# A change to a kernel

A Trainium2 kernel in raw Bass. Each change is traced through the code before it is run; then its result is given, and at the end why.

## The inputs

From the reference program:

~~~python
kernel_name = 'mk_gnn_preln_d2_gnn_r64_a1a65b'
~~~

The reference program's inputs, by name, type and shape:

~~~text
x: float32 [50000, 96]
src: int32 [12500]
dst: int32 [12500]
edge_attr_96: float32 [12500, 96]
L0_gnn_weight: float32 [3, 96, 96]
L0_gnn_w_ih: float32 [288, 96]
L0_gnn_w_hh: float32 [288, 96]
L0_gnn_b_ih: float32 [288]
L0_gnn_b_hh: float32 [288]
L1_gnn_Wq: float32 [96, 96]
L1_gnn_bq: float32 [96]
L1_gnn_Wk: float32 [96, 96]
L1_gnn_bk: float32 [96]
L1_gnn_We: float32 [96, 96]
L1_gnn_be: float32 [96]
L1_gnn_Wv: float32 [96, 96]
L1_gnn_bv: float32 [96]
~~~

## The kernel

This version passes the check below. Parts that the changes do not touch are left out, as marked.

~~~python
import numpy as np
import concourse.bass as bass
from concourse import mybir
from contextlib import ExitStack, contextmanager
N_NODES = 50000
N_EDGES = 12500
C = 96
ROUNDS = 3
HEADS = 8
HEAD_DIM = C // HEADS
P = 128
J = 3
U = P * J
# ... lines 14 to 16 left out
EDGE_UNITS = -(-N_EDGES // U)
E_TILES = EDGE_UNITS * J
# ... lines 19 to 22 left out
RANK_TILES = 100
# ... lines 24 to 28 left out
RING = 8
# ... lines 30 to 32 left out
ACTF = mybir.ActivationFunctionType
AXX = mybir.AxisListType.X
def wait(eng, sem, value):
    if isinstance(value, int) and value <= 0:
        return
    eng.wait_ge(sem, value)
# ... lines 39 to 52 left out
def exists(i, k, units):
    return not isinstance(i, int) or 0 <= RING * i + k < units
def build(nc, x, src_col, dst_col, dst_next_col, dst_tile, dst_tile_before, dst_back, dst_back_after, src_tab, rank_tab,
# ... lines 56 to 62 left out
    def dense_rows(table, first=0):
        def rows(i, k, w):
            u = RING * i + k
            start = LAST_DENSE_ROW if isinstance(u, int) and first + u == DENSE_UNITS - 1 else (first + u) * U
            return table[bass.ds(start, w * U), :].rearrange("(w p j) c -> p w (j c)", p=P, j=J)
        return rows
# ... lines 69 to 74 left out
    with ExitStack() as ctx:
        def sb(name, shape, dt=F32, stack=ctx):
            return stack.enter_context(nc.sbuf_tensor(name, shape, dt))
        def sem(name, stack=None):
            if stack is None:
                return ctx.enter_context(nc.semaphore(name))
            handle = nc.alloc_semaphore(name=name)
            taken.append(handle)
            return handle
# ... lines 84 to 98 left out
        src_idx = sb("src_idx", [P, E_TILES], I32)
# ... lines 100 to 105 left out
        tile_bias = sb("tile_bias", [RANK_TILES, 1])
        unit_column = sb("unit_column", [RANK_COLS + 1, 2 * EDGE_UNITS - 1])
        backwards = sb("backwards", [P, P])
        runs_back, rows_back = sb("runs_back", [E_TILES, P]), sb("rows_back", [E_TILES, P])
# ... lines 110 to 116 stand in the diff
        out_scattered = sem("out_scattered")
        ALL_TILES = 16 * E_TILES
        def unit_of(buf, u):
            return buf[:, bass.ds(u * J, J)]
        def gather(dest, table, idx, done, done_of=None):
            for t in range(E_TILES):
                yield lambda t=t: nc.gpsimd.indirect_dma_start(dest[:, t] if len(dest.shape) == 3 else dest[:, t:t + 1], None, table, bass.IndirectOffsetOnAxis(ap=idx[:, t:t + 1], axis=0)
                                             ).then_inc(done_of[t] if done_of else done, 16)
        with phase() as st:
            w_t_sb = sb("w_t_sb", [C, ROUNDS, C], stack=st)
            w_ih_sb = sb("w_ih_sb", [C, G3], stack=st)
            b_ih_at = sb("b_ih_at", [C + 1, G3], stack=st)
            dst_next = sb("dst_next", [P, E_TILES], I32, stack=st)
            runs_on = sb("runs_on", [P, E_TILES], stack=st)
# ... lines 131 to 136 left out
            loaded, tabs_loaded, q_made, q_stored = (sem(n, st) for n in ("loaded", "tabs_loaded", "q_made", "q_stored"))
            ones_set, ident_set, column_set, numbered = (sem(n, st) for n in ("ones_set", "ident_set", "column_set", "numbered"))
            step_made, goes_made, goes_stored, back_made = (sem(n, st) for n in ("step_made", "goes_made", "goes_stored", "back_made"))
            fused, fused_out, idx_step = sem("fused", st), sem("fused_out", st), sem("idx_step", st)
# ... lines 141 to 143 left out
            def _(sp):
                for dest, source in ((tab[:], rank_tab), (tab_before[:], rank_tab_before), (src_q[:], src_tab), (tile_dst[:], dst_tile),
                                     (tile_dst_before[:], dst_tile_before), (back_dst[:], dst_back), (back_dst_after[:], dst_back_after)):
                    sp.dma_start(dest, source).then_inc(tabs_loaded, 16)
# ... lines 148 to 153 left out
                ):
                    sp.dma_start(dest, source).then_inc(loaded, 16)
# ... lines 156 to 191 left out
            def _(dve):
# ... lines 193 to 199 left out
                nc.vector.tensor_scalar(tile_step[:, 0:RANK_COLS], tile_step[:, 0:RANK_COLS], 128.0, None, ALU.mult).then_inc(step_made, 1)
                nc.vector.tensor_scalar(tile_step[:, RANK_COLS:], tile_step[:, RANK_COLS:], 0.5, None, ALU.mult).then_inc(step_made, 1)
                dve.wait_ge(numbered, 1)
                dve.wait_ge(back_made, 1)
                nc.vector.tensor_tensor(rows_kept[:], runs_back[:], row_number[:], ALU.mult).then_inc(back_made, 1)
# ... lines 205 to 222 left out
        def stats_to_moments(dve, s, m, step, done):
            nc.vector.tensor_tensor(m[:, MEAN], s[:, :, 1], s[:, :, 4], ALU.add).then_inc(step, 1)
            nc.vector.tensor_tensor(m[:, DELTA], s[:, :, 1], s[:, :, 4], ALU.subtract).then_inc(step, 1)
            nc.vector.tensor_tensor(m[:, VAR], s[:, :, 2], s[:, :, 5], ALU.add).then_inc(step, 1)
            dve.wait_ge(step, done + 3)
            nc.vector.tensor_tensor(m[:, DELTA], m[:, DELTA], m[:, DELTA], ALU.mult).then_inc(step, 1)
            nc.vector.tensor_scalar(m[:, VAR], m[:, VAR], 1.0 / C, EPS, ALU.mult, ALU.add).then_inc(step, 1)
            dve.wait_ge(step, done + 5)
            nc.vector.scalar_tensor_tensor(out=m[:, VAR], in0=m[:, DELTA], scalar=0.25, in1=m[:, VAR],
# ... lines 232 to 253 stand in the diff
            order = [sb(f"order{k}", [RANK_COLS + 1, U], stack=st) for k in range(2)]
            counts = sb("counts", [EDGE_UNITS, U], stack=st)
            found, low, mid, high, place, column = (sb(n, [P, E_TILES], I32, stack=st) for n in ("found", "low", "mid", "high", "place", "column"))
            rows_found, is_dst = (sb(n, [P, E_TILES], stack=st) for n in ("rows_found", "is_dst"))
            apart = [st.enter_context(nc.psum_tensor(f"apart{k}", [P, 512], F32)) for k in range(2)]
            count, small, turned_counts = (st.enter_context(nc.psum_tensor(n, [P, 512], F32)) for n in ("count", "small", "turned_counts"))
            q_loaded = [sem(f"q_loaded{k}", st) for k in range(ASK_RING)]
            side_ones, sided, parted, ordered, counted, decoded, counts_out, counts_turned = (
                sem(n, st) for n in ("side_ones", "sided", "parted", "ordered", "counted", "decoded", "counts_out", "counts_turned"))
            last_back, last_final = (sb(n, [E_TILES, P], stack=st) for n in ("last_back", "last_final"))
            whole_run, carry_in = (sb(n, [E_TILES, 1], stack=st) for n in ("whole_run", "carry_in"))
            tile_ends, carries, one = sb("tile_ends", [1, 2 * E_TILES], stack=st), sb("carries", [1, E_TILES + 1], stack=st), sb("one", [1, 1], stack=st)
            flipped = sb("flipped", [P, E_TILES], stack=st)
            back_step, back_turned = sem("back_step", st), sem("back_turned", st)
            e_t = [sb(f"e_t{k}", [C + 1, U], stack=st) for k in range(E_RING)]
            e_out = [sb(f"e_out{k}", [P, J * C], stack=st) for k in range(E_RING)]
            e_ps = [st.enter_context(nc.psum_tensor(f"e_ps{k}", [P, 512], F32)) for k in range(2)]
            e_loaded = [sem(f"e_loaded{k}", st) for k in range(E_RING)]
            e_stored = [sem(f"e_stored{k}", st) for k in range(E_RING)]
            e_projected, e_copied = sem("e_projected", st), sem("e_copied", st)
            block = st.enter_context(nc.Block())
            @block.sync
            def _(sp):
# ... lines 277 to 283 stand in the diff
                        sp.dma_start(query[slot][:], cols.partition_broadcast(RANK_TILES)).then_inc(q_loaded[slot], 16)
                        sp.dma_start(side[slot][Q_ROW:Q_ROW + 1, :], cols).then_inc(q_loaded[slot], 16)
                for u in range(0, RING, 2):
                    load(u)
# ... lines 288 to 299 stand in the diff
                def compare(v):
                    pe.wait_ge(sided, v + 1)
                    wait(pe, ordered, v - 1)
                    nc.tensor.matmul(apart[v % 2][0:RANK_COLS + 1, 0:U], tile_step[:], side[v % ASK_RING][:], start=True, stop=True).then_inc(parted, 1)
                def add_up(v):
                    pe.wait_ge(ordered, v + 1)
                    nc.tensor.matmul(count[0:EDGE_UNITS, 0:U], unit_column[:, EDGE_UNITS - 1 - v:2 * EDGE_UNITS - 1 - v], order[v % 2][:],
# ... lines 307 to 313 stand in the diff
                pe.wait_ge(side_ones, 1)
                for v in range(EDGE_UNITS):
                    compare(v)
                    project(v)
# ... lines 318 to 339 left out
            def _(dve):
# ... lines 341 to 345 left out
                last.then_inc(e_copied, 1)
                nc.vector.memset(one[:], 1.0)
                nc.vector.memset(carries[:], 0.0)
                nc.vector.tensor_tensor_scan(last_back[:], runs_back[:], rows_back[:], 0.0, op0=ALU.mult, op1=ALU.add).then_inc(back_step, 1)
                nc.vector.tensor_reduce(whole_run[:], runs_back[:], axis=AXX, op=ALU.min).then_inc(back_step, 1)
                def carry_over_tiles():
# ... lines 352 to 354 left out
                    nc.vector.tensor_tensor_scan(carries[:, 1:], tile_ends[:, E_TILES:], tile_ends[:, 0:E_TILES], 0.0,
                                                 op0=ALU.mult, op1=ALU.add).then_inc(back_step, 1)
                def scan_with_carry():
# ... lines 358 to 360 left out
                    nc.vector.tensor_tensor_scan(last_final[:], runs_back[:], rows_back[:], carry_in[:], op0=ALU.mult, op1=ALU.add
                                                 ).then_inc(back_step, 1)
                def flip_tiles():
                    dve.wait_ge(back_turned, 3)
                    nc.vector.tensor_copy(flipped[:], small[:, 0:E_TILES]).then_inc(back_step, 1)
                def flip_rows():
                    dve.wait_ge(back_turned, 4)
# ... lines 368 to 377 stand in the diff
                        dve.wait_ge(parted, v + 1)
                        wait(dve, counted, v - 1)
# ... lines 380 to 385 stand in the diff
                    dve.wait_ge(counted, EDGE_UNITS)
                    nc.vector.tensor_scalar(counts[:], count[0:EDGE_UNITS, 0:U], float(RANK_COLS), None, ALU.add).then_inc(counts_out, 1)
                    dve.wait_ge(counts_turned, 1)
                    nc.vector.tensor_copy(found[:].rearrange("p (v j) -> p j v", j=J), turned_counts[:, 0:E_TILES].rearrange("p (j v) -> p j v", j=J)
# ... lines 390 to 396 left out
                    nc.vector.scalar_tensor_tensor(out=place[:], in0=high[:], scalar=float(RANK_COLS), in1=low[:], op0=ALU.mult, op1=ALU.add
                                                   ).then_inc(decoded, 1)
                    dve.wait_ge(decoded, 6)
                    nc.vector.tensor_scalar(place[:], place[:], float(-RANK_COLS - 1), None, ALU.add).then_inc(decoded, 1)
# ... lines 401 to 410 left out
                    nc.vector.tensor_tensor(rows_found[:], rows_found[:], is_dst[:], ALU.mult).then_inc(decoded, 1)
                    dve.wait_ge(decoded, 12)
                    nc.vector.tensor_tensor(src_row[:], rows_found[:], src_idx[:], ALU.add).then_inc(decoded, 1)
                decode_ranks()
                dve.wait_ge(x_rooted, 1)
                nc.vector.reciprocal(x_moment[:, RSTD], x_moment[:, DELTA]).then_inc(x_scaled, 1)
                nc.vector.tensor_scalar(x_moment[:, MEAN], x_moment[:, MEAN], 0.5, None, ALU.mult).then_inc(x_scaled, 1)
                dve.wait_ge(x_scaled, 2)
                nc.vector.scalar_tensor_tensor(out=x_moment[:, SHIFT], in0=x_moment[:, MEAN], scalar=-1.0, in1=x_moment[:, RSTD],
                                               op0=ALU.mult, op1=ALU.mult).then_inc(x_scaled, 1)
# ... lines 421 to 424 left out
            def _(act):
                def load_edges(v):
                    if v < EDGE_UNITS:
                        act.dma_start(e_t[v % E_RING][0:C, :], edge_t[:, v * U:(v + 1) * U]).then_inc(e_loaded[v % E_RING], 16)
                def edges_out(v):
                    act.wait_ge(e_projected, v + 1)
                    wait(act, e_stored[v % E_RING], 16 * (v // E_RING))
                    nc.scalar.copy(e_out[v % E_RING][:], e_ps[v % 2][:, 0:J * C]).then_inc(e_copied, 1)
                    load_edges(v + E_RING)
                    act.wait_ge(e_copied, v + 2)
                    act.dma_start(e_rows[v * P:(v + 1) * P, :], e_out[v % E_RING][:]).then_inc(e_stored[v % E_RING], 16)
# ... lines 436 to 447 stand in the diff
                    act.wait_ge(e_stored[k], 16 * E_SLOTS[k])
            @block.gpsimd
            def _(pool):
                for task in list(pool_round1(pool))[:BESIDE_MOMENTS]:
                    task()
        def gru_phase(name, units, h_source, h_dests, moment=None, fused_w=None, x_source=None, pool_work=None, overlaps=False,
                      edge_norm=False, x_here=None):
            edge, norm = fused_w is not None, moment is not None
            add_input = x_source is not None or x_here is not None
            with phase() as st:
                def ring(what, cols=C):
                    return sb(f"{name}_{what}", [P, RING, J, cols], stack=st)
                def pair_sem(what):
                    return [sem(f"{name}_{what}{k}", st) for k in range(0, RING, 2)]
                h_in = ring("h_in")
# ... lines 463 to 465 left out
                h_t = [sb(f"{name}_h_t{k}", [C + 1, U], stack=st) for k in range(2)]
                if edge:
                    v_in = ring("v_in")
                    v = ring("v_normed") if edge_norm else v_in
                    goes_on = sb(f"{name}_goes_on", [C, RING, U], stack=st)
                    agg_t = [sb(f"{name}_agg_t{k}", [C + 1, U], stack=st) for k in range(2)]
                gates = [st.enter_context(nc.psum_tensor(f"{name}_gates{k}", [P, J, 512], F32)) for k in range(2)]
                turn = st.enter_context(nc.psum_tensor(f"{name}_turn", [P, 512], F32))
                agg_ps = st.enter_context(nc.psum_tensor(f"{name}_agg_ps", [P, 512], F32))
                in_loaded, x_loaded, stored = (pair_sem(s) for s in ("in_loaded", "x_loaded", "stored"))
                turned, h_t_ready, gates_done, rz_ready = (sem(f"{name}_{s}", st) for s in ("turned", "h_t_ready", "gates_done", "rz_ready"))
                mul_done, pre_ready, n_ready, diff_done, zdiff_done, blended = (
                    sem(f"{name}_{s}", st) for s in ("mul_done", "pre_ready", "n_ready", "diff_done", "zdiff_done", "blended"))
                summed, carried, normed_act, normed_dve = (
                    sem(f"{name}_{s}", st) for s in ("summed", "carried", "normed_act", "normed_dve"))
# ... lines 481 to 487 stand in the diff
                def flat(buf, k, w):
                    return buf[:, k:k + w].rearrange("p w j c -> p w (j c)")
                def flat_all(buf, k, w):
                    return buf[:, k:k + w].rearrange("p w j c -> p (w j c)") if edge else flat(buf, k, w)
# ... lines 492 to 494 left out
                def _(sp):
                    def load(i, k):
                        if not exists(i, k, units):
                            return
                        done, w = in_loaded[k // 2], width(i, k, units)
                        sp.dma_start(flat_all(h_in, k, w), h_source(i, k, w)).then_inc(done, 16)
                        if edge:
                            sp.dma_start(flat_all(v_in, k, w), src_h[:, bass.ds((RING * i + k) * J, w * J), :].rearrange("p t c -> p (t c)")
                                         ).then_inc(done, 16)
                            sp.dma_start(goes_on[:, k:k + w].rearrange("p w e -> p (w e)"),
                                         goes_on_row[0:1, bass.ds((RING * i + k) * U, w * U)].partition_broadcast(C)).then_inc(done, 16)
                    def load_x(i, k):
                        if x_source is not None and exists(i, k, units):
                            w = width(i, k, units)
                            sp.dma_start(flat_all(x_in, k, w), x_source(i, k, w)).then_inc(x_loaded[k // 2], 16)
                    def store(i, k):
# ... lines 511 to 515 left out
                        for dest in h_dests:
                            sp.dma_start(dest(i, k, w), flat_all(h_new, k, w)).then_inc(stored[k // 2], 16)
# ... lines 518 to 521 left out
                    def body(i, k):
# ... lines 523 to 525 left out
                        if exists(*prev, units):
                            refill = (prev[0] + 1, prev[1])
                            if x_source is not None and exists(*refill, units):
                                sp.wait_ge(n_and_x, RING * prev[0] + prev[1] + 2)
                                load_x(*refill)
                            store(*prev)
                        if exists(i + 1, k, units):
                            u = RING * i + k
                            if norm:
                                sp.wait_ge(normed_act, u + 2)
# ... lines 536 to 541 stand in the diff
                                if edge:
                                    sp.wait_ge(carried, u + 2)
                            load(i + 1, k)
                    each_unit(sp, units, body)
                    end = units - 1 - (units - 1) % 2
# ... lines 547 to 551 left out
                def _(pool):
                    for task in pool_work(pool) if pool_work is not None else ():
                        task()
                @block.tensor
                def _(pe):
                    def turn_unit(i, k):
                        u = RING * i + k
                        if norm:
# ... lines 560 to 572 stand in the diff
                    turn_unit(0, 0)
                    pe.wait_ge(ones_ready, 1)
                    def body(i, k):
                        u, par = RING * i + k, k % 2
                        pe.wait_ge(h_t_ready, u + 1)
                        if edge:
                            pe.wait_ge(carried, u + 1)
                        nxt = ahead(i, k, 1)
                        if exists(*nxt, units):
                            turn_unit(*nxt)
                        wait(pe, pre_ready if edge else mul_done, u - 1)
                        for j in range(J):
                            last = nc.tensor.matmul(gates[par][:, j, 0:G3], h_t[par][:, P * j:P * (j + 1)], w_h[:],
                                                    start=True, stop=True)
                            if edge:
                                last = nc.tensor.matmul(gates[par][:, j, C:C + G3], agg_t[par][:, P * j:P * (j + 1)],
                                                        fused_w[:], start=False, stop=True, skip_group_check=True)
                        last.then_inc(gates_done, 1)
                    each_unit(pe, units, body)
                @block.scalar
                def _(act):
# ... lines 594 to 600 stand in the diff
                        nc.scalar.activation(n[:, k:k + w], pre_n[:, k:k + w], ACTF.Tanh).then_inc(n_ready, w)
                    def norm_rows(i, k):
                        u = RING * i + k
                        act.wait_ge(in_loaded[k // 2], IN * (i + 1))
                        wait(act, diff_done, u - RING + 1)
                        shift, rstd = unit_of(moment[:, SHIFT], u), unit_of(moment[:, RSTD], u)
                        for j in range(dve_tiles(k), J):
                            last = nc.scalar.activation(h[:, k, j:j + 1, :], h_in[:, k, j:j + 1, :], ACTF.Identity,
                                                        bias=shift[:, j:j + 1], scale=rstd[:, j:j + 1])
                        last.then_inc(normed_act, 1)
                    def norm_edges(i, k):
# ... lines 612 to 622 stand in the diff
                        for k in range(NORM_AHEAD):
                            norm_out(0, k)
                    turned_out(0, 0)
                    def body(i, k):
                        u = RING * i + k
                        nxt = ahead(i, k, 1)
                        if exists(*nxt, units):
                            turned_out(*nxt)
                        act.wait_ge(gates_done, u + 1)
                        wait(act, zdiff_done, u - RING + 1)
                        nc.scalar.activation(rz[:, k], gates[k % 2][:, :, C:G3], ACTF.Sigmoid).then_inc(rz_ready, 1)
                        prev = ahead(i, k, -2 - TANH_STEP)
                        if k % 2 == TANH_STEP and exists(*prev, units):
# ... lines 636 to 645 left out
                def _(dve):
                    for par in range(2):
                        last = nc.vector.memset(h_t[par][C:C + 1, :], 1.0)
                        if edge:
# ... lines 650 to 655 left out
                    def norm_dve(i, k):
                        u = RING * i + k
                        dve.wait_ge(in_loaded[k // 2], IN * (i + 1))
                        wait(dve, diff_done, u - RING + 1)
                        mean, rstd = unit_of(moment[:, MEAN], u), unit_of(moment[:, RSTD], u)
                        for j in range(dve_tiles(k)):
# ... lines 662 to 667 stand in the diff
                        dve.wait_ge(summed, u + 1)
                        wait(dve, carried, u)
                        wait(dve, gates_done, u - 1)
                        nc.vector.tensor_tensor_scan(agg_t[par][0:C, :], goes_on[:, k, :], agg_ps[0:C, 0:U], agg_t[1 - par][0:C, U - 1:U],
                                                     op0=ALU.mult, op1=ALU.add).then_inc(carried, 1)
                        yield
                    def multiply(i, k):
                        u = RING * i + k
                        dve.wait_ge(rz_ready, u + 1)
                        wait(dve, n_ready, u - RING + 1)
                        nc.vector.tensor_tensor(pre_n[:, k], gates[k % 2][:, :, 0:C], rz[:, k, :, 0:C], ALU.mult).then_inc(mul_done, 1)
                    def add_edges(i, k):
                        u = RING * i + k
                        dve.wait_ge(mul_done, u + 1)
                        nc.vector.tensor_tensor(pre_n[:, k], gates[k % 2][:, :, G3:G3 + C], pre_n[:, k], ALU.add).then_inc(pre_ready, 1)
                    def add_bias(i, k):
                        u, w = RING * i + k, width(i, k, units)
                        dve.wait_ge(mul_done, u + w)
                        pre = pre_n[:, k:k + w].rearrange("p w j c -> p (w j) c")
                        nc.vector.tensor_tensor(pre, b_in[:, 0:w * J, :], pre, ALU.add).then_inc(pre_ready, w)
                    def take_diff(i, k):
# ... lines 689 to 695 stand in the diff
                            nc.vector.tensor_tensor(out_, h_, n_, ALU.subtract).then_inc(diff_done, w)
                    def scale_diff(i, k):
                        u, w = RING * i + k, width(i, k, units)
                        dve.wait_ge(diff_done, u + w)
                        z = rz[:, k:k + w, :, C:2 * C]
                        nc.vector.tensor_tensor(diff[:, k:k + w], z, diff[:, k:k + w], ALU.mult).then_inc(zdiff_done, w)
                    def add_x(i, k):
                        u, w = RING * i + k, width(i, k, units)
                        if x_here is not None:
                            n_ = n[:, k:k + w].rearrange("p w j c -> p (w j) c")
                            nc.vector.tensor_tensor(n_, x_here[:, bass.ds(u * J, w * J), :], n_, ALU.add).then_inc(n_and_x, w)
                            return
                        dve.wait_ge(x_loaded[k // 2], 16 * (i + 1))
                        nc.vector.tensor_tensor(n[:, k:k + w], x_in[:, k:k + w], n[:, k:k + w], ALU.add).then_inc(n_and_x, w)
                    def blend(i, k):
                        u, w = RING * i + k, width(i, k, units)
                        dve.wait_ge(zdiff_done, u + w)
                        if add_input:
# ... lines 714 to 722 stand in the diff
                    def body(i, k):
                        nxt, later = ahead(i, k, 1), ahead(i, k, NORM_AHEAD)
                        last, older = ahead(i, k, -2 - k % 2), ahead(i, k, -4 - k % 2)
                        carry = carry_steps(*nxt) if edge and exists(*nxt, units) else iter(())
                        next(carry, None)
                        if edge:
                            if k % 2 == 0 and exists(*older, units):
                                scale_diff(*older)
                            if k % 2 and exists(*older, units):
                                blend(*older)
                            next(carry, None)
                            if k % 2 == 0 and add_input and exists(*older, units):
# ... lines 735 to 740 left out
                        else:
                            multiply(i, k)
                            if k % 2 == 0:
                                if exists(*last, units):
                                    add_bias(*last)
                                if exists(*older, units):
                                    scale_diff(*older)
                                    if add_input:
                                        add_x(*older)
                            else:
                                if exists(*older, units):
# ... lines 752 to 759 stand in the diff
                    if not edge:
                        add_bias(*end)
                    if units % 2:
                        blend(*ahead(*end, -4))
# ... lines 764 to 769 left out
                            add_x(*pair)
                        blend(*pair)
                    dve.wait_ge(blended, units)
        gru_phase("all1", DENSE_UNITS, dense_rows(x), [dense_rows(h_tab[0])], moment=x_moment,
# ... lines 774 to 790 stand in the diff
                dve.wait_ge(e_scaled, 1)
                nc.vector.scalar_tensor_tensor(out=edge_moment[:, SHIFT], in0=edge_moment[:, MEAN], scalar=-0.5, in1=edge_moment[:, RSTD],
                                               op0=ALU.mult, op1=ALU.mult).then_inc(e_scaled, 1)
                dve.wait_ge(e_scaled, 2)
            @block.scalar
            def _(act):
                act.wait_ge(e_step, MOMENT_STEPS)
                nc.scalar.activation(edge_moment[:, DELTA], edge_moment[:, VAR], ACTF.Sqrt).then_inc(e_rooted, 1)
        def edge_sources(i, k, w):
            return dst_h[:, bass.ds((RING * i + k) * J, w * J), :].rearrange("p t c -> p (t c)")
        gru_phase("edge1", EDGE_UNITS, edge_sources, [edge_part(h_tab[0])], fused_w=w_f[0], edge_norm=True)
        def pool_round2(pool):
            yield from gather(src_h, h_tab[0], src_row, got_h[0])
            yield lambda: pool.wait_ge(got_h[0], ALL_TILES)
        gru_phase("all2", DENSE_UNITS, dense_rows(h_tab[0]), [dense_rows(h_tab[1])], pool_work=pool_round2, overlaps=True)
        gru_phase("edge2", EDGE_UNITS, edge_part(h_tab[0]), [edge_part(h_tab[1])], fused_w=w_f[1])
        def pool_round3(pool):
            yield from gather(src_h, h_tab[1], src_row, got_h[1])
            yield lambda: pool.wait_ge(got_h[1], ALL_TILES)
# ... lines 810 to 813 left out
        def pool_x1_dst(pool):
            yield from gather(dst_h, x1_edge, dst_row_idx, got_x1_dst)
            yield lambda: pool.wait_ge(got_x1_dst, ALL_TILES)
        gru_phase("all3b", DENSE_UNITS - FIRST_PART, dense_rows(h_tab[1], FIRST_PART), [dense_rows(out, FIRST_PART)],
                  x_source=dense_rows(x, FIRST_PART), pool_work=pool_x1_dst, overlaps=True)
        with phase() as st:
# ... lines 820 to 823 left out
            NORM_RING = 4
            NORM_AHEAD = NORM_RING - 1
# ... lines 826 to 835 left out
            turn = st.enter_context(nc.psum_tensor("att_turn", [P, 512], F32))
            sums = st.enter_context(nc.psum_tensor("att_sums", [P, 512], F32))
            in_loaded = [sem(f"att_in_loaded{k}", st) for k in range(RING)]
# ... lines 839 to 841 left out
            (dst_seen, src_seen, moment_step, rooted, scaled, s_normed, d_normed, s_turned, d_turned, s_t_ready, h_t_ready, projected, q_ready, kq_done, kqe_done,
             score_summed, clipped, weights_ready, msg_ready, summed, carried, back_done, z_added, z_inverted, mix_done, mixed,
             ones_ready) = (sem(f"att_{n}", st) for n in names)
            block = st.enter_context(nc.Block())
            @block.sync
            def _(sp):
                def load(i, k):
                    if exists(i, k, EDGE_UNITS):
                        sp.dma_start(goes_on[k][:], goes_on_row[0:1, bass.ds((RING * i + k) * U, U)].partition_broadcast(M_COLS)
                                     ).then_inc(in_loaded[k], 16)
                        sp.dma_start(e[k][:], mask_rows(e_rows, i, k)).then_inc(in_loaded[k], 16)
# ... lines 853 to 859 left out
            def _(pool):
# ... lines 861 to 873 left out
                pool.wait_ge(out_scattered, ALL_TILES)
            @block.tensor
            def _(pe):
                pe.wait_ge(ones_ready, 1)
                def turn_sources(i, k):
                    u = RING * i + k
                    pe.wait_ge(s_normed, u + 1)
                    wait(pe, h_t_ready, u)
# ... lines 882 to 891 left out
                def project(i, k, tiles=range(J)):
                    u, par = RING * i + k, k % 2
                    pe.wait_ge(h_t_ready, u + 1)
                    wait(pe, msg_ready, u - 1)
# ... lines 896 to 902 left out
                def sum_edges(i, k):
                    u, par = RING * i + k, k % 2
                    pe.wait_ge(msg_ready, u + 1)
                    wait(pe, mix_done, u)
# ... lines 907 to 920 left out
                def body(i, k):
                    prev, nxt, later = ahead(i, k, -1), ahead(i, k, 1), ahead(i, k, 2)
# ... lines 923 to 938 left out
            def _(act):
                def norm_sources(i, k):
# ... lines 941 to 943 left out
                    wait(act, d_turned, u - NORM_RING + 1)
                    rows_u = unit_of(src_h, u)
                    for j in range(J):
                        m = k * J + j
                        last = nc.scalar.activation(hs[k % NORM_RING][:, j:j + 1, :], rows_u[:, j:j + 1], ACTF.Relu,
                                                    bias=src_moment[:, SHIFT, m:m + 1], scale=src_moment[:, RSTD, m:m + 1])
                    last.then_inc(s_normed, 1)
                def norm_destinations(i, k):
                    u = RING * i + k
                    rows_u, shift, rstd = unit_of(dst_h, u), unit_of(dst_moment[:, SHIFT], u), unit_of(dst_moment[:, RSTD], u)
                    for j in range(J):
                        last = nc.scalar.activation(hd[k % NORM_RING][:, j:j + 1, :], rows_u[:, j:j + 1], ACTF.Relu,
                                                    bias=shift[:, j:j + 1], scale=rstd[:, j:j + 1])
                    last.then_inc(d_normed, 1)
                def root(m, after):
                    act.wait_ge(moment_step, after)
                    nc.scalar.activation(m[:, DELTA], m[:, VAR], ACTF.Sqrt).then_inc(rooted, 1)
                def sources_out(i, k):
                    u = RING * i + k
                    wait(act, projected, u - 1)
                    act.wait_ge(s_turned, u + 1)
                    nc.scalar.copy(hs_t[k % 2][0:C, :], turn[0:C, 0:U]).then_inc(s_t_ready, 1)
                def destinations_out(i, k):
                    u = RING * i + k
                    act.wait_ge(d_turned, u + 1)
                    nc.scalar.copy(hd_t[k % 2][0:C, :], turn[0:C, 0:U]).then_inc(h_t_ready, 1)
# ... lines 970 to 979 left out
                def query(i, k):
                    u = RING * i + k
                    act.wait_ge(projected, u + 1)
                    wait(act, kq_done, u - 1)
                    nc.scalar.activation(q[k % 2][:], projs[k % 2][:, :, 2 * C:3 * C], ACTF.Copy, scale=float(HEAD_DIM) ** -0.5).then_inc(q_ready, 1)
                query(0, 0)
                def body(i, k):
                    u = RING * i + k
                    nxt, later, normed = ahead(i, k, 1), ahead(i, k, 2), ahead(i, k, NORM_AHEAD)
# ... lines 989 to 1005 left out
            def _(dve):
# ... lines 1007 to 1012 left out
                def source_stats(i, k):
                    u = RING * i + k
                    dve.wait_ge(x1_tile_got[k], 16 * J * (i + 1))
                    rows_u = unit_of(src_h, u)
                    for j in range(J):
                        m = k * J + j
                        last = nc.vector.bn_stats(src_stats[:, m:m + 1, :], rows_u[:, j:j + 1])
                    last.then_inc(src_seen, 1)
# ... lines 1021 to 1050 left out
                def destination_stats(i, k):
                    stats_u, rows_u = unit_of(dst_stats, RING * i + k), unit_of(dst_h, RING * i + k)
# ... lines 1053 to 1108 left out
def kernel(x, src, dst, edge_attr_96, L0_gnn_weight, L0_gnn_w_ih, L0_gnn_w_hh, L0_gnn_b_ih, L0_gnn_b_hh,
# ... lines 1110 to 1115 left out
    src, dst, edge = a(src), a(dst), a(edge_attr_96)
# ... lines 1117 to 1166 left out
~~~

## The check

Each version is built for the chip and then run in the instruction-level simulator with its race detector on. The run must end, and the outputs must be finite and agree with the reference within bounds. A version can fail by a data race, a semaphore race, a deadlock, NaN or inf, wrong values, a read of memory that it has not written, or a refusal by the build. The simulator fills memory that was never written with NaN and refuses most reads of bytes that still belong to an earlier tile.

## Change 1, to the kernel above

~~~diff
--- before.py
+++ after.py
@@ -110,7 +110,8 @@
         edge_moment = sb("edge_moment", [P, 5, 2 * E_TILES])
         src_h = sb("src_h", [P, E_TILES, C])
         dst_h = sb("dst_h", [P, E_TILES, C])
-        got_x_src, got_x_dst = sem("got_x_src"), sem("got_x_dst")
+        src_got = [sem(f"src_got{k}") for k in range(RING)]
+        got_x_dst = sem("got_x_dst")
         got_h = [sem(f"got_h{i}") for i in range(ROUNDS - 1)]
         x1_tile_got = [sem(f"x1_tile_got{k}") for k in range(RING)]
         got_x1_dst = sem("got_x1_dst")
@@ -232,22 +233,33 @@
                                            op0=ALU.mult, op1=ALU.add).then_inc(step, 1)
         MEAN, DELTA, VAR, RSTD, SHIFT = range(5)
         MOMENT_STEPS = 6
+        edge_stats = sb("edge_stats", [P, 2 * E_TILES, 6])
+        e_seen = sem("e_seen")
+        def source_stats(dve, u):
+            dve.wait_ge(src_got[u % RING], 16 * J * (u // RING + 1))
+            for t in range(u * J, u * J + J):
+                last = nc.vector.bn_stats(edge_stats[:, t:t + 1], src_h[:, t:t + 1])
+            last.then_inc(e_seen, 1)
         early = ExitStack()
         x_moment = sb("x_moment", [P, 5, DENSE_UNITS * J], stack=early)
         def pool_round1(pool):
-            yield from gather(src_h, x, src_idx, got_x_src)
+            for t, task in enumerate(gather(src_h, x, src_idx, None, [src_got[t // J % RING] for t in range(E_TILES)])):
+                u = t // J
+                if t % J == 0 and u >= RING:
+                    yield lambda u=u: pool.wait_ge(src_got[u % RING], 16 * J * (u // RING))
+                yield task
             yield from gather(dst_h, x, dst_safe, got_x_dst)
-            yield lambda: pool.wait_ge(got_x_src, ALL_TILES)
             yield lambda: pool.wait_ge(got_x_dst, ALL_TILES)
-        BESIDE_MOMENTS = 7 * E_TILES // 10
-        ASK_RING, E_RING = 2, 3
+        BESIDE_MOMENTS = E_TILES + EDGE_UNITS - RING
+        ASK_RING, E_RING, X_RING = 8, 4, 16
+        STATS_EVERY, STATS_LAG, STATS_BESIDE = 4, 20, 24
         E_SLOTS = [len(range(k, EDGE_UNITS, E_RING)) for k in range(E_RING)]
         ASK_EVERY = 4
         BACK_AT = (12, 24, 36, 48)
         with phase() as st:
-            x_rows = sb("x_rows", [P, RING, U * C // P], stack=st)
+            x_rows = sb("x_rows", [P, X_RING, U * C // P], stack=st)
             x_stats = sb("x_stats", [P, DENSE_UNITS * J, 6], stack=st)
-            x_loaded = [sem(f"x_loaded{k}", st) for k in range(0, RING, 2)]
+            x_loaded = [sem(f"x_loaded{k}", st) for k in range(0, X_RING, 2)]
             x_seen, x_step, x_rooted, x_scaled = (sem(n, st) for n in ("x_seen", "x_step", "x_rooted", "x_scaled"))
             query = [sb(f"query{k}", [RANK_TILES, U], stack=st) for k in range(ASK_RING)]
             side = [sb(f"side{k}", [JOIN_ROWS, U], stack=st) for k in range(ASK_RING)]
@@ -277,7 +289,8 @@
                 def load(u):
                     if u < DENSE_UNITS:
                         w = width(u // RING, u % RING, DENSE_UNITS)
-                        sp.dma_start(x_rows[:, u % RING:u % RING + w], dense_rows(x)(u // RING, u % RING, w)).then_inc(x_loaded[u % RING // 2], 16)
+                        slot = u % X_RING
+                        sp.dma_start(x_rows[:, slot:slot + w], dense_rows(x)(u // RING, u % RING, w)).then_inc(x_loaded[slot // 2], 16)
                 def load_query(v):
                     if v < EDGE_UNITS:
                         slot, cols = v % ASK_RING, q_row[0:1, v * U:(v + 1) * U]
@@ -288,12 +301,14 @@
                 sp.wait_ge(side_ones, 1)
                 for v in range(ASK_RING):
                     load_query(v)
+                for u in range(RING, X_RING, 2):
+                    load(u)
                 for u in range(0, DENSE_UNITS, 2):
                     sp.wait_ge(x_seen, min(u + 2, DENSE_UNITS))
-                    load(u + RING)
+                    load(u + X_RING)
                     if u % ASK_EVERY == 2 and u >= 6:
                         v = u // ASK_EVERY - 1
-                        sp.wait_ge(counted, v + 1)
+                        sp.wait_ge(parted, v + 1)
                         load_query(v + ASK_RING)
             @block.tensor
             def _(pe):
@@ -307,7 +322,7 @@
                                      start=v == 0, stop=v == EDGE_UNITS - 1).then_inc(counted, 1)
                 def project(v):
                     pe.wait_ge(e_loaded[v % E_RING], 16 * (v // E_RING + 1))
-                    wait(pe, e_copied, v - 1)
+                    wait(pe, e_copied, v)
                     for j in range(J):
                         last = nc.tensor.matmul(e_ps[v % 2][:, C * j:C * (j + 1)], e_t[v % E_RING][:, P * j:P * (j + 1)], w_e_sb[:], start=True, stop=True)
                     last.then_inc(e_projected, 1)
@@ -368,10 +383,11 @@
                     nc.vector.tensor_copy(dst_row_idx[:], small[:, 0:E_TILES]).then_inc(back_step, 1)
                 back_tasks = dict(zip(BACK_AT, (carry_over_tiles, scan_with_carry, flip_tiles, flip_rows)))
                 for u in range(DENSE_UNITS):
-                    dve.wait_ge(x_loaded[u % RING // 2], 16 * (u // RING + 1))
+                    slot = u % X_RING
+                    dve.wait_ge(x_loaded[slot // 2], 16 * (u // X_RING + 1))
                     stats_u = unit_of(x_stats, u)
                     for j in range(J):
-                        last = nc.vector.bn_stats(stats_u[:, j:j + 1], x_rows[:, u % RING:u % RING + 1, j * C:(j + 1) * C])
+                        last = nc.vector.bn_stats(stats_u[:, j:j + 1], x_rows[:, slot:slot + 1, j * C:(j + 1) * C])
                     last.then_inc(x_seen, 1)
                     if u % ASK_EVERY == 2:
                         v = u // ASK_EVERY
@@ -380,6 +396,8 @@
                         nc.vector.tensor_scalar(order[v % 2][:], apart[v % 2][0:RANK_COLS + 1, 0:U], 256.0, -1.0, ALU.min, ALU.max).then_inc(ordered, 1)
                     if u in back_tasks:
                         back_tasks[u]()
+                    if u % STATS_EVERY == 0 and 0 <= u - STATS_LAG < STATS_EVERY * STATS_BESIDE:
+                        source_stats(dve, (u - STATS_LAG) // STATS_EVERY)
                 dve.wait_ge(x_seen, DENSE_UNITS)
                 stats_to_moments(dve, x_stats, x_moment, x_step, 0)
                 def decode_ranks():
@@ -436,12 +454,15 @@
                 act.wait_ge(e_copied, 1)
                 for v in range(E_RING):
                     load_edges(v)
+                def take_sides(v):
+                    if v < EDGE_UNITS:
+                        act.wait_ge(q_loaded[v % ASK_RING], 32 * (v // ASK_RING + 1))
+                        nc.scalar.activation(side[v % ASK_RING][0:RANK_TILES, :], query[v % ASK_RING][:], ACTF.Sign, bias=tile_bias[:]).then_inc(sided, 1)
+                for v in range(3):
+                    take_sides(v)
                 for v in range(EDGE_UNITS):
-                    act.wait_ge(q_loaded[v % ASK_RING], 32 * (v // ASK_RING + 1))
-                    nc.scalar.activation(side[v % ASK_RING][0:RANK_TILES, :], query[v % ASK_RING][:], ACTF.Sign, bias=tile_bias[:]).then_inc(sided, 1)
-                    if v:
-                        edges_out(v - 1)
-                edges_out(EDGE_UNITS - 1)
+                    edges_out(v)
+                    take_sides(v + 3)
                 act.wait_ge(x_step, MOMENT_STEPS)
                 nc.scalar.activation(x_moment[:, DELTA], x_moment[:, VAR], ACTF.Sqrt).then_inc(x_rooted, 1)
                 for k in range(E_RING):
@@ -481,7 +502,7 @@
                 ones_ready, n_and_x = sem(f"{name}_ones_ready", st), sem(f"{name}_n_and_x", st)
                 IN = 16 * (1 + 2 * edge)
                 OUT = 16 * len(h_dests)
-                NORM_AHEAD = 2 if edge else 4
+                NORM_AHEAD = 4
                 STORE_LAG = 6 if norm else 2
                 TANH_STEP = 0 if edge else 1
                 block = st.enter_context(nc.Block())
@@ -536,6 +557,7 @@
                                 sp.wait_ge(normed_dve, u + 2)
                             elif edge_norm:
                                 sp.wait_ge(normed_act, u + 2)
+                                sp.wait_ge(normed_dve, u + 2)
                                 sp.wait_ge(carried, u + 2)
                             else:
                                 sp.wait_ge(diff_done, u + 2)
@@ -560,13 +582,15 @@
                             pe.wait_ge(normed_act, u + 1)
                             pe.wait_ge(normed_dve, u + 1)
                         elif edge_norm:
-                            pe.wait_ge(normed_act, u + 1)
+                            pe.wait_ge(normed_dve, u + 1)
                         else:
                             pe.wait_ge(in_loaded[k // 2], IN * (i + 1))
                         for j in range(J):
                             last = nc.tensor.transpose(turn[0:C, P * j:P * (j + 1)], h[:, k, j, :], ident[:])
                         last.then_inc(turned, 1)
                         if edge:
+                            if edge_norm:
+                                pe.wait_ge(normed_act, u + 1)
                             for j in range(J):
                                 last = nc.tensor.transpose(agg_ps[0:C, P * j:P * (j + 1)], v[:, k, j, :], ident[:])
                             last.then_inc(summed, 1)
@@ -594,7 +618,7 @@
                     def turned_out(i, k):
                         u = RING * i + k
                         act.wait_ge(turned, u + 1)
-                        nc.scalar.activation(h_t[k % 2][0:C, :], turn[0:C, 0:U], ACTF.Relu if norm else ACTF.Copy).then_inc(h_t_ready, 1)
+                        nc.scalar.activation(h_t[k % 2][0:C, :], turn[0:C, 0:U], ACTF.Relu if norm or edge_norm else ACTF.Copy).then_inc(h_t_ready, 1)
                     def tanh(i, k):
                         u, w = RING * i + k, width(i, k, units)
                         act.wait_ge(pre_ready, u + w)
@@ -612,11 +636,10 @@
                         u = RING * i + k
                         act.wait_ge(in_loaded[k // 2], IN * (i + 1))
                         wait(act, diff_done, u - RING + 1)
-                        for first, source, dest in ((0, v_in, v), (E_TILES, h_in, h)):
-                            shift, rstd = (unit_of(edge_moment[:, m, first:first + E_TILES], u) for m in (SHIFT, RSTD))
-                            for j in range(J):
-                                last = nc.scalar.activation(dest[:, k, j:j + 1, :], source[:, k, j:j + 1, :], ACTF.Relu,
-                                                            bias=shift[:, j:j + 1], scale=rstd[:, j:j + 1])
+                        shift, rstd = (unit_of(edge_moment[:, m, 0:E_TILES], u) for m in (SHIFT, RSTD))
+                        for j in range(J):
+                            last = nc.scalar.activation(v[:, k, j:j + 1, :], v_in[:, k, j:j + 1, :], ACTF.Relu,
+                                                        bias=shift[:, j:j + 1], scale=rstd[:, j:j + 1])
                         last.then_inc(normed_act, 1)
                     norm_out = norm_edges if edge_norm else norm_rows
                     if norm or edge_norm:
@@ -662,6 +685,15 @@
                             last = nc.vector.tensor_scalar(h[:, k, j:j + 1, :], h_in[:, k, j:j + 1, :], mean[:, j:j + 1], rstd[:, j:j + 1],
                                                            ALU.subtract, ALU.mult)
                         last.then_inc(normed_dve, 1)
+                    def norm_dve_edges(i, k):
+                        u = RING * i + k
+                        dve.wait_ge(in_loaded[k // 2], IN * (i + 1))
+                        wait(dve, diff_done, u - RING + 1)
+                        shift, rstd = (unit_of(edge_moment[:, m, E_TILES:2 * E_TILES], u) for m in (SHIFT, RSTD))
+                        for j in range(J):
+                            last = nc.vector.tensor_scalar(h[:, k, j:j + 1, :], h_in[:, k, j:j + 1, :], rstd[:, j:j + 1], shift[:, j:j + 1],
+                                                           ALU.mult, ALU.add)
+                        last.then_inc(normed_dve, 1)
                     def carry_steps(i, k):
                         u, par = RING * i + k, k % 2
                         dve.wait_ge(in_loaded[k // 2], IN * (i + 1))
@@ -689,7 +721,7 @@
                         u, w = RING * i + k, width(i, k, units)
                         dve.wait_ge(n_ready, u + w)
                         out_, h_, n_ = (b[:, k:k + w].rearrange("p w j c -> p (w j) c") for b in (diff, h, n))
-                        if norm:
+                        if norm or edge_norm:
                             nc.vector.scalar_tensor_tensor(out=out_, in0=h_, scalar=0.0, in1=n_, op0=ALU.max, op1=ALU.subtract
                                                            ).then_inc(diff_done, w)
                         else:
@@ -714,9 +746,10 @@
                             dve.wait_ge(n_and_x, u + w)
                         dve.wait_ge(stored[k // 2], OUT * i + 1)
                         nc.vector.tensor_tensor(h_new[:, k:k + w], n[:, k:k + w], diff[:, k:k + w], ALU.add).then_inc(blended, w)
-                    if norm:
+                    norm_h = norm_dve_edges if edge_norm else norm_dve
+                    if norm or edge_norm:
                         for k in range(NORM_AHEAD):
-                            norm_dve(0, k)
+                            norm_h(0, k)
                     if edge:
                         for _ in carry_steps(0, 0):
                             pass
@@ -752,8 +785,8 @@
                                     blend(*older)
                                 if exists(*last, units):
                                     take_diff(*last)
-                        if norm and exists(*later, units):
-                            norm_dve(*later)
+                        if (norm or edge_norm) and exists(*later, units):
+                            norm_h(*later)
                     each_unit(dve, units, body)
                     end = ahead(0, 0, units - 1 - (units - 1) % 2)
                     older = ahead(*end, -2)
@@ -774,17 +807,17 @@
                   pool_work=lambda pool: list(pool_round1(pool))[BESIDE_MOMENTS:], overlaps=True)
         early.close()
         with phase() as st:
-            edge_stats = sb("edge_stats", [P, 2 * E_TILES, 6], stack=st)
-            e_seen, e_step, e_rooted, e_scaled = (sem(n, st) for n in ("e_seen", "e_step", "e_rooted", "e_scaled"))
+            e_step, e_rooted, e_scaled = (sem(n, st) for n in ("e_step", "e_rooted", "e_scaled"))
             block = st.enter_context(nc.Block())
             @block.vector
             def _(dve):
-                for n, (rows, got) in enumerate(((src_h, got_x_src), (dst_h, got_x_dst))):
-                    dve.wait_ge(got, ALL_TILES)
-                    for t in range(E_TILES):
-                        last = nc.vector.bn_stats(edge_stats[:, n * E_TILES + t:n * E_TILES + t + 1], rows[:, t:t + 1])
-                    last.then_inc(e_seen, 1)
-                dve.wait_ge(e_seen, 2)
+                for u in range(STATS_BESIDE, EDGE_UNITS):
+                    source_stats(dve, u)
+                dve.wait_ge(got_x_dst, ALL_TILES)
+                for t in range(E_TILES):
+                    last = nc.vector.bn_stats(edge_stats[:, E_TILES + t:E_TILES + t + 1], dst_h[:, t:t + 1])
+                last.then_inc(e_seen, 1)
+                dve.wait_ge(e_seen, EDGE_UNITS + 1)
                 stats_to_moments(dve, edge_stats, edge_moment, e_step, 0)
                 dve.wait_ge(e_rooted, 1)
                 nc.vector.reciprocal(edge_moment[:, RSTD], edge_moment[:, DELTA]).then_inc(e_scaled, 1)
~~~

### Trace

**Step 1. Hunks in order.**
- Semaphores: `got_x_src` becomes eight `src_got[k]`.
- `edge_stats` and `e_seen` move to the outer scope. `source_stats(dve, u)` is new. `pool_round1` gains waits. `BESIDE_MOMENTS`, `ASK_RING` 2→8, `E_RING` 3→4, `X_RING` 16, and eight `x_loaded`.
- SP: `load` uses `u % X_RING`, with extra prefetch; `load_query` is gated by `parted`, not `counted`.
- PE: `project` waits `e_copied >= v`, was `v - 1`.
- DVE moments loop: new slots and interleaved `source_stats`.
- ACT: `take_sides` runs three ahead of `edges_out`.
- GRU: `NORM_AHEAD` is 4 everywhere; in edge1 `h` is normalised on DVE without the Relu, which moves to `turned_out` and `take_diff`; the waits on `normed_dve` are added.
- Edge-moment phase: remaining stats for units 24..32, then dst.

Constants: U=384, DENSE_UNITS=131 (50000/384), EDGE_UNITS=33, E_TILES=99.

**Step 2. Gathers.** Do the task counts match the slice? There are 99 source gathers plus a wait for each u=8..32, which is 25: 124 tasks. `E_TILES + EDGE_UNITS - RING` = 99+33-8 = 124. The first phase takes exactly those; all1 takes 99 dst gathers and one wait. Unit 0 raises `src_got[0]` to 48. Unit 8 is preceded by `wait_ge(src_got[0], 48)`, so generations never mix. Unit 32 waits 192 and ends at 240, and `source_stats(32)` waits 16*3*5=240. A partial count from a later DMA cannot meet an earlier wait, the hazard the Trainium skill's DMA page warns of for shared semaphores.

**Step 3. Stats coverage.** u%4==0 with 0<=u-20<96 gives u=20..112, indices 0..23. The later phase does 24..32. `e_seen` is 24+9+1=34, and the wait is `EDGE_UNITS + 1`=34. Every column 0..98 is written, and 99..197 by the dst loop. The removed pool wait on `got_x_src` is replaced: DVE waits reach the final generation of all eight slots (units 24..31 at 192, unit 32 at 240) before edge1 reads `src_h` or round 2 overwrites it. Pool never waits on DVE here, so no cycle is formed.

**Step 4. x ring.** Pair u=0 goes to slot 0; u=16 is loaded after `x_seen >= 2`. u=130 has slot 2, width 1; slot 2 is loaded at 2,18,...,130, nine times, and DVE waits 16*(130//16+1)=144. Prefetch covers 0..7, then 8..15 after the queries; refills begin at 16. Slots are even and at most 14, so `slot + w` stays within 16.

**Step 5. Query ring.** Refill of v+8 writes `query[slot]` and the Q row of `side[slot]` after `parted >= v+1`. `compare(v)` read `side`, and it had waited `sided >= v+1`, so Sign had read `query`. Nothing in `add_up` reads either one, so dropping `counted` is sound. The Sign for v+8 waits `q_loaded` 64, which follows that refill. SP at u=6,10,...,130 handles v=0..31; 0..24 are the ones needed.

**Step 6. PE and ACT.** `e_copied` starts with one DVE increment; copy v makes it v+2. `project(v)` overwrites bank `e_ps[v%2]`, last read by copy v-2, which makes the value v. The old `v - 1` leaned on Sign v following copy v-2; now Sign v is only behind copy v-3, and the new `wait(pe, e_copied, v)` is exactly what is needed. At v=0 it is skipped; `e_loaded` still implies ACT passed `e_copied >= 1`.
Deadlock? `project(v)` needs `edges_out(v-2)`, ahead of which stand Signs up to v; `edges_out(v-2)` needs `e_projected` v-1. Progress holds. `compare(v)` needs Sign v, issued after `edges_out(v-3)`. Sign 8 needs SP's u=6 refill, which needs only parted 1 and x_seen 8. No cycle.
`e_t` slot reuse follows `e_projected >= v+1`. `e_out` reuse waits 16*(v//4); the store follows the copy's own wait.

**Step 7. Ones rows.** The memsets of rows in `side` and `e_t` lie in left-out lines. More slots need filling; whether those loops follow the ring constants is not shown.

**Step 8. Edge1 arithmetic.** SHIFT is -mean*rstd, so `h_in * rstd + shift` with two fp32 `[P, 1]` scalars is legal and equals the old affine. Columns `E_TILES:2*E_TILES` are dst. Relu commutes with the transpose and is applied by `turned_out`; `take_diff` uses `max(h,0)-n`. `v` still gets Relu on ACT before its transpose. No other printed user reads raw `h`.

**Step 9. Edge1 ordering.** PE waits `normed_dve` before transposing `h` and `normed_act` before `v`. SP refills `h_in`, `v_in`, `goes_on` after both plus `carried`. Rewriting `h` slot waits `diff_done >= u-7`; that implies n_ready, gates, h_t, turned for the old unit, and `v` was consumed before `carried`.

**Step 10. Does lookahead 4 with STORE_LAG 2 hang?** Norm of u+8 happens in body u+4 and needs SP's body(u) load, which sits behind storing pair u-2 if the hidden `prev` is lag 2. That pair is blended in odd body b with b-5=u-2, b=u+3. DVE body u+3 needs `summed` for u+4 (normed at body u), `rz_ready` from ACT body u+3 and tanh of pair u from ACT body u+2. None needs body u+4, so it proceeds by one body's margin. The `diff_done >= u-3` wait at body u, u even, needs pair u-4; its tanh ran at ACT body u-2 and its diff by DVE body u-1 at the latest. Initial norms 0..3 need only loads. The placement of `norm_out` in ACT's body is partly unseen.

**Step 11. Space.** Moments phase: x_rows +9216, query +9216, side +9216, e_t +1536, e_out +1152, edge_stats +4752. With `src_h`+`dst_h` 76032 and the other printed buffers, about 170 KB, under 208 KiB. Edge1 is tighter: rings 8×9216+18432=92160, goes_on 12288, h_t and agg_t 6144: 110592; persistent 76032+3960+4752=84744; 195336 for these against about 212,800. That leaves about 17,500 for weights, indices, identity and the smaller tensors, most of whose declarations are left out. The shapes suggested by use come to perhaps 13 to 15 KB. The total cannot be formed; this is a residual risk, as is the attention phase, which also carries the 4752 bytes now.

**Step 12. Weighing.** No printed line gives a fault. The riskiest new access is `project(v)` writing `e_ps[v % 2]` while ACT may be reading it, closed by `wait(pe, e_copied, v)`. The rest of the doubt sits in SBUF space and in the unseen memsets. The forecast is a pass.

Verdict before the run: it passes the check (chance of passing: 83 in 100).

### Result

The version passed the check. It also gave the right result on a Trainium2 chip.

## Why change 1 passed

A near version failed with a data race:

~~~text
PsumBankConflict: PSUM bank conflict (core 0): Activation READ(e_ps0) and the earlier PE WRITE(e_ps0) both use PSUM bank 5, partitions 0-31, and nothing orders them: the earlier instruction is PE instruction #17 and engine Activation is only synchronized with PE instructions through #7.
Prior Instruction I-431 :  PE Matmult out=[dt.float32@e_ps0_set+96:[[512, 128], [1, 96]]] in=[dt.float32@w_e_sb_set:[[96, 97], [1, 96]], dt.float32@e_t2_set+128:[[384, 97], [1, 128]]] start_tensor_calc=True stop_tensor_calc=True tile_size=(128, 128) tile_position=(0, 0) 
[cut]
~~~

From that version to this one:

~~~diff
--- before.py
+++ after.py
@@ -323,5 +323,5 @@
                 def project(v):
                     pe.wait_ge(e_loaded[v % E_RING], 16 * (v // E_RING + 1))
-                    wait(pe, e_copied, v - 1)
+                    wait(pe, e_copied, v)
                     for j in range(J):
                         last = nc.tensor.matmul(e_ps[v % 2][:, C * j:C * (j + 1)], e_t[v % E_RING][:, P * j:P * (j + 1)], w_e_sb[:], start=True, stop=True)
~~~

The easiest place to break is `e_ps[v % 2]`. Before `project(v)` writes it, ACT must have finished copy v-2.

The old ACT loop issued Sign v after `edges_out(v - 2)`, so `pe.wait_ge(sided, v + 1)` in `compare(v)` ordered the bank and `wait(pe, e_copied, v - 1)` could be one short. Now `take_sides(v + 3)` follows `edges_out(v)`, so Sign v proves only copy v-3. DVE adds 1 to `e_copied` first, hence copy v-2 brings it to v, and `wait(pe, e_copied, v)` is exact.

The near version keeps `v - 1`. Its message names Activation READ(e_ps0) against a PE write with `e_t2` at `e_ps0` +96. Slot 2 of four and the even bank make this likely `project(2)`, j = 1, against copy 0: the wait for 1 is met by DVE alone.

The rule is in the message (same bank and partitions, nothing orders them). The Trainium skill's PSUM page agrees: two engines on one bank and quadrant at the same time raise `PSUM_COLLISION`.

The trace in hindsight. The forecast was right. Step 6 decided it: Sign v is "only behind copy v-3" and copy v makes `e_copied` v+2, so the wait must be v. The near run confirms this. One number is too narrow: step 5 says that the Sign for v+8 waits `q_loaded` 64, which holds only for v below 8; in general the wait is `32 * (v // ASK_RING + 1)` for the Sign's own v, so unit 16 waits 96. The argument there is unchanged. Recounted and standing: 124 gather tasks, `e_seen` 34, `x_loaded` 144 for the last unit, and about 17,500 bytes left in edge1 before weights, indices, identity and the smaller tensors. Step 7 (ones rows), step 10 (placement of ACT's `norm_out` and SP's `prev`) and step 11 (weights, indices, and the rough 170 KB) rested on left-out lines or estimates. The pass settles that the build fits, that the unseen memsets cover the larger rings, and that the lookahead of 4 does not hang.

To carry over. When an engine's work is reordered to run further ahead, recount each wait that guards a reused PSUM bank on its own, since a value one short may have been covered by the old issue order behind another semaphore.
